# A change to a kernel

A Trainium2 kernel in Tile. Each change is traced through the code before it is run; then its result is given, and at the end why.

## The inputs

From the reference program:

~~~python
kernel_name = 'mk_xattn_ffn_d2_seqx_r4_23f0f0'
~~~

The reference program's inputs, by name, type and shape:

~~~text
x: float32 [2, 1024, 256]
ctx_1024: float32 [2, 64, 256]
L0_xattn_Wq: float32 [256, 512]
L0_xattn_Wk: float32 [256, 512]
L0_xattn_Wv: float32 [256, 512]
L0_xattn_Wo: float32 [512, 256]
L0_xattn_bo: float32 [256]
L0_ffn_W1: float32 [8, 1024, 256]
L0_ffn_b1: float32 [8, 1024]
L0_ffn_W2: float32 [8, 256, 1024]
L0_ffn_b2: float32 [8, 256]
L1_xattn_Wq: float32 [256, 256]
L1_xattn_Wk: float32 [256, 256]
L1_xattn_Wv: float32 [256, 256]
L1_xattn_Wo: float32 [256, 256]
L1_ffn_gamma_x: float32 [256]
L1_ffn_gamma_slot: float32 [256]
L1_ffn_slot_embeds: float32 [8, 128, 256]
L1_ffn_w1: float32 [256, 1024]
L1_ffn_w2: float32 [1024, 256]
~~~

## The kernel

This version passes the check below. Parts that the changes do not touch are left out, as marked.

~~~python
from contextlib import ExitStack
import concourse.bass as bass
import concourse.tile as tile
from concourse import mybir
from concourse.bass import ds, ts
from concourse.masks import make_identity
from concourse._compat import with_exitstack
FP = mybir.dt.float32
AF = mybir.ActivationFunctionType
ALU = mybir.AluOpType
AX = mybir.AxisListType
PSUM = bass.MemoryType.PSUM
P = 128
B = 2
S = 1024
D = 256
DC = D // P
NK = 64
QT = 4
QN = QT * P
NQ = B * S // QN
LN_EPS = 1e-5
RMS_EPS = 1e-12
H0, DH0, WIN, KJ = 8, 64, 4, 16
C0 = H0 * DH0 // P
NBW = B * WIN
NG, FF = 8, 1024
OC = FF // P
GN = B * S // NG
H1, DH1 = 16, 16
C1 = H1 * DH1 // P
NPR = 4
NSLOT = 1024
EC = NSLOT // P
ST = S // P
XW = D + 2
@with_exitstack
def tile_kernel(
    ctx: ExitStack,
    tc: tile.TileContext,
    x: bass.AP,
# ... lines 42 to 55 left out
    slots_in: bass.AP,
    m1: bass.AP,
    m2: bass.AP,
    out: bass.AP,
):
    nc = tc.nc
    const = ctx.enter_context(tc.tile_pool(name="const", bufs=1))
    stat = ctx.enter_context(tc.tile_pool(name="stat", bufs=4))
    psum = ExitStack()
    ps = [
        psum.enter_context(tc.tile_pool(name=f"ps_{i}", bufs=4, space=PSUM)) for i in range(2)
    ]
    def bank(name, side=0):
        return ps[side].tile([P, 512], FP, tag="bank", name=name)
    ident = const.tile([P, P], FP, name="ident")
    make_identity(nc, ident)
    ones = const.tile([P, P], FP, name="ones")
    nc.gpsimd.memset(ones, 1.0)
    p_half = const.tile([P, QT], FP, name="p_half")
    nc.gpsimd.memset(p_half, 0.5)
    m_half = const.tile([P, QT], FP, name="m_half")
    nc.gpsimd.memset(m_half, -0.5)
    xq = [const.tile([P, QT, D], FP, name=f"x{q}") for q in range(NQ)]
    sm_in = const.tile([P, NG * OC + 2 * DC], FP, name="sm_in")
    b1s = sm_in[:, 0 : NG * OC].rearrange("p (g c) -> p g c", g=NG)
    gxs = sm_in[:, NG * OC :].rearrange("p (c k) -> p c k", k=2)
    gx, gs = gxs[:, :, 0], gxs[:, :, 1]
    ggx = const.tile([P, DC], FP, name="ggx")
    parity = const.tile([P, 2], FP, name="parity")
    nc.vector.tensor_reduce(
        parity,
        ident.rearrange("p (hp e d) -> p e hp d", e=2, d=DH1),
        AX.XY,
        ALU.add,
    )
    seT = const.tile([P, DC, NSLOT], FP, name="seT")
    def rows(ap, p=P):
        return ap.rearrange("(c p) n -> p c n", p=p)
    def moments(xt, name):
        st = stat.tile([P, QT, 6], FP, tag="bn", name=f"bn_{name}")
        mv = stat.tile([P, QT, 2], FP, tag="mv", name=f"mv_{name}")
        for t in range(QT):
            nc.vector.bn_stats(st[:, t, :], xt[:, t, :])
            nc.vector.bn_aggr(mv[:, t, :], st[:, t, :])
        rstd = stat.tile([P, QT], FP, tag="rstd", name=f"rstd_{name}")
        nc.gpsimd.tensor_scalar(rstd, mv[:, :, 1], LN_EPS, None, ALU.add)
        nc.gpsimd.tensor_tensor(rstd, rstd, m_half, ALU.pow)
        return mv, rstd
    def transposed(src, dst, name, side=0):
        for c in range(DC):
            pt = bank(f"pt_{name}_{c}", side)
            for t in range(QT):
                nc.tensor.transpose(pt[:, ts(t, P)], src[:, t, ts(c, P)], ident)
            nc.any.tensor_copy(dst[:, c, :], pt)
    with (
        tc.tile_pool(name="w1p", bufs=1, side="right") as w1p,
        tc.tile_pool(name="ln", bufs=2, side="right") as lnp,
    ):
        wq1s = w1p.tile([P, DC, D], FP, name="wq1s")
        wk1s = w1p.tile([P, DC, D], FP, name="wk1s")
        wv1s = w1p.tile([P, DC, D], FP, name="wv1s")
        wo1s = w1p.tile([P, DC, D], FP, name="wo1s")
        se = w1p.tile([P, EC, D], FP, name="se")
        cps = w1p.tile([P, DC * (2 * B + 1) * NK], FP, name="cps")
        ctxd = cps[:, 0 : DC * 2 * B * NK].rearrange("p (c b e s) -> p c b e s", c=DC, b=B, e=2)
        pes = cps[:, DC * 2 * B * NK :].rearrange("p (c s) -> p c s", c=DC)
        def layernorm(xt, name, side=0):
            mv, rstd = moments(xt, name)
            hn = lnp.tile([P, QT, D], FP, tag="hn", name=f"hn_{name}")
            for t in range(QT):
                nc.vector.tensor_scalar(
                    hn[:, t, :], xt[:, t, :], mv[:, t, 0:1], rstd[:, t : t + 1],
                    ALU.subtract, ALU.mult,
                )
            hT = lnp.tile([P, DC, QN], FP, tag="hT", name=f"hT_{name}")
            transposed(hn, hT, name, side)
            return hT
        wide = ExitStack()
        wff = wide.enter_context(tc.tile_pool(name="wff", bufs=3))
        ffc = wide.enter_context(tc.tile_pool(name="ffc", bufs=1))
        weights = {}
        def load_group(g, parts=1):
            w1g = wff.tile([P, OC, D], FP, tag="w1g", name=f"w1g_{g}")
            w2g = wff.tile([P, OC, D], FP, tag="w2g", name=f"w2g_{g}")
            for i in range(parts):
                c = ts(i, OC // parts)
                for t_, w_ in ((w1g, w1), (w2g, w2T)):
                    nc.sync.dma_start(
                        out=t_[:, c, :],
                        in_=w_[g].rearrange("(p c) n -> p c n", c=OC)[:, c, :],
                    )
            weights[g] = (w1g, w2g)
        b2z = ffc.tile([P, NG, D], FP, name="b2z")
        bo_bc = ffc.tile([P, D], FP, name="bo_bc")
        mts, bss = [], []
        def product(g):
# ... lines 152 to 164 left out
            mt = ffc.tile([P, DC, D], FP, name=f"mt_{g}")
# ... lines 166 to 188 left out
        def bias(g):
            pb = bank(f"pbs_{g}", 1)
            nc.tensor.matmul(pb[:, 0:D], lhsT=ones, rhs=b2z[:, g, :], start=True, stop=True)
            bs = ffc.tile([P, D], FP, name=f"bs_{g}")
            nc.any.tensor_copy(bs, pb[:, 0:D])
            bss.append(bs)
        def feed_forward(q):
            hT = layernorm(xq[q], f"f0_{q}")
            for i in range(QN // GN):
                g = q * (QN // GN) + i
                xg = xq[q][:, ts(i, 2), :]
                nc.gpsimd.tensor_tensor(
                    xg, xg, bss[g].unsqueeze(1).to_broadcast([P, 2, D]), ALU.add
                )
                po = bank(f"po_{g}")
                for t in range(2):
                    for dc in range(DC):
                        nc.tensor.matmul(
                            po[:, ts(t, D)],
                            lhsT=hT[:, dc, ds(i * GN + t * P, P)],
                            rhs=mts[g][:, dc, :],
                            start=(dc == 0),
                            stop=(dc == DC - 1),
                        )
                nc.vector.tensor_tensor(
                    xg, xg, po.rearrange("p (t d) -> p t d", t=2), ALU.add
                )
        def load_layer1():
            for t_, s_ in (
                (wk1s, wk1T), (wv1s, wv1T), (wq1s, wq1T), (wo1s, wo1T), (se, slots_in),
            ):
                nc.sync.dma_start(out=t_, in_=rows(s_))
        with tc.tile_pool(name="p0", bufs=1) as p0, tc.tile_pool(name="a0", bufs=2) as a0:
            wk0s = p0.tile([P, DC, H0 * DH0], FP, name="wk0s")
            wv0s = p0.tile([P, DC, H0 * DH0], FP, name="wv0s")
            wq0s = p0.tile([P, C0, D], FP, name="wq0s")
            wo0s = p0.tile([P, C0, D], FP, name="wo0s")
            xr = x.rearrange("(q t p) d -> q p t d", t=QT, p=P)
            nc.scalar.dma_start(out=cps, in_=cp)
            nc.scalar.dma_start(out=sm_in, in_=small)
            nc.scalar.dma_start(out=bo_bc, in_=bo0.partition_broadcast(P))
            nc.gpsimd.memset(b2z, 0.0)
            nc.scalar.dma_start(out=b2z[0:1], in_=b2.unsqueeze(0))
            nc.sync.dma_start(out=wk0s, in_=rows(wk0))
            nc.sync.dma_start(out=wv0s, in_=rows(wv0))
            load_group(0, 4)
            nc.sync.dma_start(out=wq0s, in_=rows(wq0T))
            nc.sync.dma_start(out=xq[0], in_=xr[0])
            load_group(1)
            nc.sync.dma_start(out=wo0s, in_=rows(wo0))
            nc.sync.dma_start(out=xq[1], in_=xr[1])
            load_group(2)
            for q in range(2, NQ):
                nc.sync.dma_start(out=xq[q], in_=xr[q])
            product(0)
            hcT = p0.tile([P, DC, B, NK], FP, name="hcT")
            nc.vector.tensor_tensor(
                hcT,
                ctxd[:, :, :, 0, :],
                pes.unsqueeze(2).to_broadcast([P, DC, B, NK]),
                ALU.add,
            )
            kT = p0.tile([P, C0, P], FP, name="kT")
            vblk = p0.tile([P, C0, NBW, 2, KJ], FP, name="vblk")
            nc.gpsimd.memset(vblk, 0.0)
            nc.gpsimd.tensor_scalar(bo_bc, bo_bc, 1.0 / H0, None, ALU.mult)
            pk = bank("pk0")
            for c in range(C0):
                for dc in range(DC):
                    nc.tensor.matmul(
                        pk[:, ts(c, P)],
                        lhsT=wk0s[:, dc, ts(c, P)],
# ... lines 261 to 282 left out
            wk = p0.tile([P, DC, NBW, H0 * KJ], FP, name="wk")
# ... lines 284 to 300 left out
            vw = p0.tile([P, NBW, D], FP, name="vw")
# ... lines 302 to 318 left out
            def attention0(q):
# ... lines 320 to 330 left out
                NGR = QT * H0
                pscv = psc.rearrange("p (g j) -> p g j", j=KJ)
                mx = stat.tile([P, NGR], FP, tag="mx", name=f"mx_{q}")
                nc.vector.tensor_reduce(mx, pscv, AX.X, ALU.max)
                e_t = a0.tile([P, NGR, KJ], FP, tag="e_t", name=f"e_{q}")
# ... lines 336 to 339 left out
                sm = stat.tile([P, NGR], FP, tag="sm", name=f"sm_{q}")
                nc.vector.tensor_reduce(sm, e_t, AX.X, ALU.add)
                nc.vector.reciprocal(sm, sm)
                at = a0.tile([P, NGR, KJ], FP, tag="at", name=f"at_{q}")
# ... lines 344 to 350 left out
                atT = a0.tile([P, QN], FP, tag="atT", name=f"atT_{q}")
# ... lines 352 to 398 left out
        with (
            tc.tile_pool(name="a1c", bufs=1, side="right") as a1c,
            tc.tile_pool(name="a1", bufs=2, side="right") as a1,
        ):
            def norm_slots():
                sq = a1c.tile([P, D], FP, name="sq")
                sn = a1c.tile([P, EC], FP, name="sn")
                p_half8 = a1c.tile([P, EC], FP, name="p_half8")
                nc.gpsimd.memset(p_half8, 0.5)
                for c in range(EC):
                    nc.scalar.activation(
                        sq, se[:, c, :], AF.Square, accum_out=sn[:, c : c + 1]
                    )
                nc.gpsimd.tensor_tensor(sn, sn, p_half8, ALU.pow)
                nc.vector.tensor_scalar(sn, sn, RMS_EPS, None, ALU.max)
                nc.vector.reciprocal(sn, sn)
                nc.vector.tensor_scalar(sn, sn, float(D) ** 0.5, None, ALU.mult)
                for c in range(EC):
                    nc.vector.tensor_scalar(
                        se[:, c, :], se[:, c, :], sn[:, c : c + 1], None, ALU.mult
                    )
                nc.vector.tensor_tensor(ggx, gx, gs, ALU.mult)
            def turn_slot_rows(dc, h):
                pt = bank(f"pse_{dc}_{h}", 1)
                for c in range(4):
                    nc.tensor.transpose(pt[:, ts(c, P)], se[:, 4 * h + c, ts(dc, P)], ident)
                nc.vector.tensor_scalar(
                    seT[:, dc, ts(h, 512)], pt, ggx[:, dc : dc + 1], None, ALU.mult
                )
            kblk = a1c.tile([P, C1, B, 2, NK], FP, name="kblk")
# ... lines 429 to 447 left out
            vblk1 = a1c.tile([P, B, H1 // 2, 2, DH1], FP, name="vblk1")
# ... lines 449 to 463 left out
            vsum = a1c.tile([P, C1, B], FP, name="vsum")
# ... lines 465 to 482 left out
            def queries(q):
                qTs[q] = a1.tile([P, C1, QN], FP, tag="qT", name=f"qT_{q}")
                for c in range(C1):
                    pq = bank(f"pq_{q}_{c}", 1)
                    for dc in range(DC):
                        nc.tensor.matmul(
                            pq,
                            lhsT=wq1s[:, dc, ts(c, P)],
                            rhs=hTs[q][:, dc, :],
                            start=(dc == 0),
                            stop=(dc == DC - 1),
                        )
                    nc.any.tensor_copy(qTs[q][:, c, :], pq)
            def output(q):
                for i in range(2):
                    pf = bank(f"pf_{q}_{i}", 1)
                    for k in range(2):
                        for c in range(C1):
                            nc.tensor.matmul(
                                pf[:, ts(k, D)],
                                lhsT=oTs[q][:, c, ts(2 * i + k, P)],
                                rhs=wo1s[:, c, :],
                                start=(c == 0),
                                stop=(c == C1 - 1),
                            )
                    xi = xq[q][:, ts(i, 2), :]
                    nc.vector.tensor_tensor(
                        xi, xi, pf.rearrange("p (t d) -> p t d", t=2), ALU.add
                    )
            hTs[0] = layernorm(xq[0], "a1_0", 1)
            queries(0)
            feed_forward(NQ - 1)
            wide.close()
            norm_slots()
            for q in range(NQ):
                b = q * QN // S
                oTs[q] = a1.tile([P, C1, QN], FP, tag="oT", name=f"oT_{q}")
                for c in range(C1):
                    psgs = [bank(f"psg_{q}_{c}_{j}") for j in range(NPR)]
                    for j in range(NPR):
                        r = ds(32 * j, 32)
                        nc.tensor.matmul(
                            psgs[j],
                            lhsT=kblk[r, c, b].rearrange("p e s -> p (e s)"),
                            rhs=qTs[q][r, c, :],
                            start=True,
                            stop=True,
                        )
                    sg = a1.tile([P, NPR, QN], FP, tag="sg", name=f"sg_{q}_{c}")
                    for j in range(NPR):
                        nc.scalar.activation(
                            sg[:, j, :], psgs[j], AF.Tanh, scale=0.5 * DH1**-0.5
                        )
                    if c == 0:
                        if q + 1 < NQ:
                            hTs[q + 1] = layernorm(xq[q + 1], f"a1_{q + 1}", 1)
                        if q > 0:
                            output(q - 1)
                            turn_slot_rows(*divmod(q - 1, 2))
                    elif q + 1 < NQ:
                        queries(q + 1)
                    po = bank(f"poT_{q}_{c}", 1)
                    for j in range(NPR):
                        nc.tensor.matmul(
                            po[ds(32 * j, 32), :],
                            lhsT=vblk1[:, b, NPR * c + j].rearrange("p e d -> p (e d)"),
                            rhs=sg[:, j, :],
                            start=True,
                            stop=True,
                        )
                    nc.vector.tensor_scalar(
                        oTs[q][:, c, :], po, 0.5, vsum[:, c, b : b + 1], ALU.mult, ALU.add
                    )
            turn_slot_rows(1, 1)
            output(NQ - 1)
    psum.close()
    ps = [
        ctx.enter_context(
            tc.tile_pool(name=f"pm_{i}", bufs=n, space=PSUM, reuse_waits="tile")
        )
        for i, n in enumerate((4, 2, 2))
    ]
    outr = out.rearrange("(q t p) d -> q p t d", t=QT, p=P)
    QB = NQ // B
    keep = [
        ctx.enter_context(
            tc.tile_pool(name=f"keep_{b}", bufs=1, side=("left", "right")[b], reuse_waits="tile")
        )
        for b in range(B)
    ]
    slp = ctx.enter_context(
        tc.tile_pool(name="slp", bufs=1, side="right", reuse_waits="tile")
    )
    dsp = ExitStack()
    md = dsp.enter_context(tc.tile_pool(name="md", bufs=1, side="right", reuse_waits="tile"))
    work = ExitStack()
    mw = work.enter_context(tc.tile_pool(name="mw", bufs=2, reuse_waits="tile"))
    ctx.enter_context(tc.manual_schedule(engines={mybir.EngineType.Activation}))
    xhs, xhTs = {}, {}
    lgs = [[None] * ST for _ in range(B)]
    ecTs = [[None] * ST for _ in range(B)]
    ecs, rmaxs, zcs, mTs, mbs = {}, {}, {}, {}, {}
    def copy(engine, dst, src):
        if engine == 0:
            nc.scalar.copy(dst, src)
        else:
            nc.vector.tensor_copy(dst, src)
    def norm_tokens(q):
        mv, rstd = moments(xq[q], f"m_{q}")
        f = stat.tile([P, QT], FP, tag="f", name=f"f_{q}")
        nc.gpsimd.tensor_tensor(f, mv[:, :, 1], p_half, ALU.pow)
        nc.vector.tensor_scalar(f, f, float(D) ** 0.5, None, ALU.mult)
        nc.vector.tensor_tensor(f, f, rstd, ALU.mult)
        nc.vector.tensor_scalar(f, f, RMS_EPS, None, ALU.max)
        nc.vector.reciprocal(f, f)
        nc.vector.tensor_tensor(f, f, rstd, ALU.mult)
        nc.vector.tensor_scalar(f, f, float(D) ** 0.5, None, ALU.mult)
        xh = keep[q // QB].tile([P, QT, XW], FP, name=f"xh_{q}")
        nc.gpsimd.memset(xh[:, :, D:XW], 1.0)
        for t in range(QT):
            nc.vector.tensor_scalar(
                xh[:, t, 0:D], xq[q][:, t, :], mv[:, t, 0:1], f[:, t : t + 1],
                ALU.subtract, ALU.mult,
            )
        xhs[q] = xh
    def turn_tokens(q):
        xhT = mw.tile([P, DC, QN], FP, tag="xhT", name=f"xhT_{q}")
        for c in range(DC):
            pt = bank(f"pt_m_{q}_{c}", 1)
            for t in range(QT):
                nc.tensor.transpose(pt[:, ts(t, P)], xhs[q][:, t, ts(c, P)], ident)
            copy(c, xhT[:, c, :], pt)
        xhTs[q] = xhT
    def logits(b, s):
        q, t = b * QB + s // QT, s % QT
        if s == 0:
            zcs[b] = stat.tile([P, ST], FP, tag="zc", name=f"zc_{b}")
            rmaxs[b] = md.tile([P, NSLOT], FP, tag="rmax", name=f"rmax_{b}")
        lg = keep[b].tile([P, NSLOT], FP, tag=f"lg_{s}", name=f"lg_{b}_{s}")
        lgs[b][s] = lg
        for n in range(NSLOT // 512):
            pl = bank(f"pl_{b}_{s}_{n}", 0)
            for dc in range(DC):
                nc.tensor.matmul(
                    pl,
                    lhsT=xhTs[q][:, dc, ts(t, P)],
                    rhs=seT[:, dc, ts(n, 512)],
                    start=(dc == 0),
                    stop=(dc == DC - 1),
                )
            copy(n, lg[:, ts(n, 512)], pl)
        nm = stat.tile([P, 1], FP, tag="nm", name=f"nm_{b}_{s}")
        nc.vector.tensor_reduce(nm, lg, AX.X, ALU.max, negate=True)
        ec = mw.tile([P, NSLOT], FP, tag="ec", name=f"ec_{b}_{s}", bufs=3)
        nc.scalar.activation(ec, lg, AF.Exp, bias=nm, accum_out=zcs[b][:, s : s + 1])
        ecs[b, s] = ec
        if s > 0:
            nc.vector.tensor_tensor(
                rmaxs[b], lgs[b][0] if s == 1 else rmaxs[b], lg, ALU.max
            )
    def turn(b, s):
        ecT = keep[b].tile([P, EC, P], FP, name=f"ecT_{b}_{s}")
        for c4 in range(EC // 4):
            pe = bank(f"pe_{b}_{s}_{c4}", 1)
            for c in range(4):
                nc.tensor.transpose(pe[:, ts(c, P)], ecs[b, s][:, ts(4 * c4 + c, P)], ident)
            copy(c4, ecT[:, ts(c4, 4), :], pe.rearrange("p (c n) -> p c n", c=4))
        ecTs[b][s] = ecT
    def largest(b):
        mT = stat.tile([P, EC], FP, tag="mT", name=f"mT_{b}")
        for h in range(EC // 4):
            pm = bank(f"pm_{b}_{h}", 2)
            for c in range(4):
                nc.tensor.transpose(pm[:, ts(c, P)], rmaxs[b][:, ts(4 * h + c, P)], ident)
            nc.vector.tensor_reduce(
                mT[:, ts(h, 4)], pm.rearrange("p (c n) -> p c n", c=4), AX.X, ALU.max
            )
        dg = mw.tile([P, EC, P], FP, tag="ec", name=f"dg_{b}", bufs=3)
        nc.vector.tensor_tensor(
            dg,
            ident.unsqueeze(1).to_broadcast([P, EC, P]),
            mT.unsqueeze(2).to_broadcast([P, EC, P]),
            ALU.mult,
        )
        mTs[b] = dg
    def spread(b):
        dgf = mTs[b].rearrange("p c n -> p (c n)")
        mb = md.tile([P, NSLOT], FP, tag="mb", name=f"mb_{b}")
        for n in range(NSLOT // 512):
            pb = bank(f"pb_{b}_{n}", 2)
            nc.tensor.matmul(pb, lhsT=ones, rhs=dgf[:, ts(n, 512)], start=True, stop=True)
            copy(n, mb[:, ts(n, 512)], pb)
        mbs[b] = mb
    def less(b, s):
        nc.gpsimd.tensor_tensor(lgs[b][s], lgs[b][s], mbs[b], ALU.subtract)
    def dispatch(b, s):
        nc.scalar.activation(lgs[b][s], lgs[b][s], AF.Exp)
    slTs, prs, pts, sls, hss = {}, {}, {}, {}, {}
    def gather(b, c):
        pz = bank(f"psl_{b}_{c}", 0)
        for s in range(ST):
            nc.tensor.matmul(
                pz[:, 0:XW],
                lhsT=lgs[b][s][:, ts(c, P)],
                rhs=xhs[b * QB + s // QT][:, s % QT, :],
                start=(s == 0),
                stop=(s == ST - 1),
            )
        rz = stat.tile([P, 1], FP, tag="rz", name=f"rz_{b}_{c}")
        nc.vector.reciprocal(rz, pz[:, D : D + 1])
        sl = m12.tile([P, D], FP, tag="sl", name=f"sl_{b}_{c}", bufs=2)
        nc.vector.tensor_scalar(sl, pz[:, 0:D], rz, None, ALU.mult)
        sls[c] = sl
    def turn_slots(b, c):
        if c % 2 == 0:
            pts[c // 2] = bank(f"pst_{b}_{c // 2}", 1)
        pt = pts[c // 2]
        for dc in range(DC):
            nc.tensor.transpose(
                pt[:, ds(dc * 2 * P + (c % 2) * P, P)], sls[c][:, ts(dc, P)], ident
            )
        if c % 2:
            for dc in range(DC):
                nc.vector.tensor_scalar(
                    slTs[b][:, dc, ds((c // 2) * 2 * P, 2 * P)], pt[:, ts(dc, 2 * P)],
                    gx[:, dc : dc + 1], None, ALU.mult,
                )
    def hidden(b, g, fc):
        ph = bank(f"pmh_{b}_{g}_{fc}", 0)
        for dc in range(DC):
            nc.tensor.matmul(
                ph,
                lhsT=m1s[:, dc, ts(fc, P)],
                rhs=slTs[b][:, dc, ts(g, 512)],
                start=(dc == 0),
                stop=(dc == DC - 1),
            )
        if fc % 2 == 0:
            hss[b, g, fc // 2] = keep[b].tile(
                [P, 2, 512], FP, tag=f"lg_{4 * g + fc // 2}", name=f"mh_{b}_{g}_{fc}"
            )
        nc.scalar.activation(hss[b, g, fc // 2][:, fc % 2, :], ph, AF.Gelu)
    def processed(b, g, c2):
        pp = bank(f"pp_{b}_{g}_{c2}", 2)
        for k in range(2):
            for fc in range(OC):
                nc.tensor.matmul(
                    pp[:, ts(k, D)],
                    lhsT=hss[b, g, fc // 2][:, fc % 2, ts(2 * c2 + k, P)],
                    rhs=m2s[:, fc, :],
                    start=(fc == 0),
                    stop=(fc == OC - 1),
                )
        nc.vector.tensor_copy(
            prs[b][:, ds(4 * g + 2 * c2, 2), :], pp.rearrange("p (k d) -> p k d", k=2)
        )
    def combine(b, s):
        q, t = b * QB + s // QT, s % QT
        pc = bank(f"pc_{b}_{s}", 0)
        for c in range(EC):
            nc.tensor.matmul(
                pc[:, 0:D],
                lhsT=ecTs[b][s][:, c, :],
                rhs=prs[b][:, c, :],
                start=(c == 0),
                stop=(c == EC - 1),
            )
        nc.vector.scalar_tensor_tensor(
            xq[q][:, t, :], pc[:, 0:D], zcs[b][:, s : s + 1], xq[q][:, t, :],
            ALU.mult, ALU.add,
        )
        nc.sync.dma_start(out=outr[q][:, t, :], in_=xq[q][:, t, :])
    LAG = 2
    norm_tokens(0)
    turn_tokens(0)
    for u in range(B * ST + LAG):
        b, s = divmod(u, ST)
        if u >= LAG:
            turn(*divmod(u - LAG, ST))
        if b < B:
            if s % QT == 1:
                q = u // QT + 1
                if q < NQ:
                    norm_tokens(q)
            logits(b, s)
            if s % QT == 2:
                q = u // QT + 1
                if q < NQ:
                    turn_tokens(q)
        v = u - ST
        if v == 1:
            nc.vector.reciprocal(zcs[0], zcs[0])
            largest(0)
        if v == 2:
            spread(0)
        if 2 <= v < 2 + ST:
            less(0, v - 2)
        if 3 <= v < 3 + ST:
            dispatch(0, v - 3)
    dispatch(0, ST - 1)
    nc.vector.reciprocal(zcs[1], zcs[1])
    largest(1)
    spread(1)
    work.close()
    m12 = ctx.enter_context(tc.tile_pool(name="m12", bufs=1, reuse_waits="tile"))
    m1s = m12.tile([P, DC, FF], FP, name="m1s")
    m2s = m12.tile([P, OC, D], FP, name="m2s")
    nc.sync.dma_start(out=m1s, in_=rows(m1))
    nc.sync.dma_start(out=m2s, in_=rows(m2))
    prp = None
    for b in range(B):
        slTs[b] = slp.tile([P, DC, NSLOT], FP, tag="slT", name=f"slT_{b}")
        for c in range(EC):
            gather(b, c)
            if c > 0:
                turn_slots(b, c - 1)
            if b == 0:
                less(1, c)
                if c > 0:
                    dispatch(1, c - 1)
        if b == 0:
            dispatch(1, ST - 1)
            dsp.close()
            prp = ctx.enter_context(
                tc.tile_pool(name="prp", bufs=1, side="right", reuse_waits="tile")
            )
        prs[b] = prp.tile([P, EC, D], FP, tag="pr", name=f"pr_{b}")
        hidden(b, 0, 0)
        turn_slots(b, EC - 1)
        for fc in range(1, OC):
            hidden(b, 0, fc)
        for fc in range(2):
            hidden(b, 1, fc)
        for c2 in range(2):
            processed(b, 0, c2)
        for fc in range(2, OC):
            hidden(b, 1, fc)
        for c2 in range(2):
            processed(b, 1, c2)
        for s in range(ST):
            combine(b, s)
def kernel(**inputs):
    import numpy as _np
    import concourse.bacc as _bacc
    from concourse.bass_utils import run_bass_kernel_spmd as _run
    a = {k: _np.asarray(v) for k, v in inputs.items()}
    pos = _np.arange(NK, dtype=_np.float32)[:, None]
    denom = _np.power(
        _np.float32(10000.0), 2.0 * _np.arange(D // 2, dtype=_np.float32) / _np.float32(D)
# ... lines 832 to 836 left out
    def by_row(t):
        return t.reshape(DC, P, -1).transpose(1, 0, 2).reshape(P, -1)
# ... lines 839 to 863 left out
    for name, v in laid:
        v = _np.ascontiguousarray(v)
        arrays[f"in_{name}_dram"] = v
        args.append(
            nc.dram_tensor(
# ... lines 869 to 871 left out
    args.append(nc.dram_tensor("out_0_dram", (B * S, D), FP, kind="ExternalOutput").ap())
# ... lines 873 to 877 left out
~~~

## The check

Each version is built for the chip and then run in the instruction-level simulator with its race detector on. The run must end, and the outputs must be finite and agree with the reference within bounds. A version can fail by a data race, a semaphore race, a deadlock, NaN or inf, wrong values, a read of memory that it has not written, or a refusal by the build. The simulator fills memory that was never written with NaN and refuses most reads of bytes that still belong to an earlier tile. Tile gives a tile its slot at its first write; tiles of one tag take their slots in the order in which the code first writes them, while other ready work may be reordered; a deadlock over slots is found when the kernel is built.

## Change 1, to the kernel above

~~~diff
--- before.py
+++ after.py
@@ -21,6 +21,7 @@
 NQ = B * S // QN
 LN_EPS = 1e-5
 RMS_EPS = 1e-12
+BIG = 3.4028234e38
 H0, DH0, WIN, KJ = 8, 64, 4, 16
 C0 = H0 * DH0 // P
 NBW = B * WIN
@@ -61,9 +62,8 @@
     nc = tc.nc
     const = ctx.enter_context(tc.tile_pool(name="const", bufs=1))
     stat = ctx.enter_context(tc.tile_pool(name="stat", bufs=4))
-    psum = ExitStack()
     ps = [
-        psum.enter_context(tc.tile_pool(name=f"ps_{i}", bufs=4, space=PSUM)) for i in range(2)
+        ctx.enter_context(tc.tile_pool(name=f"ps_{i}", bufs=4, space=PSUM)) for i in range(2)
     ]
     def bank(name, side=0):
         return ps[side].tile([P, 512], FP, tag="bank", name=name)
@@ -71,6 +71,8 @@
     make_identity(nc, ident)
     ones = const.tile([P, P], FP, name="ones")
     nc.gpsimd.memset(ones, 1.0)
+    zero = const.tile([P, 1], FP, name="zero")
+    nc.gpsimd.memset(zero, 0.0)
     p_half = const.tile([P, QT], FP, name="p_half")
     nc.gpsimd.memset(p_half, 0.5)
     m_half = const.tile([P, QT], FP, name="m_half")
@@ -107,6 +109,199 @@
             for t in range(QT):
                 nc.tensor.transpose(pt[:, ts(t, P)], src[:, t, ts(c, P)], ident)
             nc.any.tensor_copy(dst[:, c, :], pt)
+    outr = out.rearrange("(q t p) d -> q p t d", t=QT, p=P)
+    QB = NQ // B
+    keep, pools = {}, {}
+    def open_pool(name, **kw):
+        pools[name] = ctx.enter_context(
+            tc.tile_pool(name=name, bufs=1, reuse_waits="tile", **kw)
+        )
+        return pools[name]
+    def open_keep(b):
+        keep[b] = open_pool(f"keep_{b}", side=("left", "right")[b])
+    xhs, xhTs = {}, {}
+    lgs = [[None] * ST for _ in range(B)]
+    ecTs = [[None] * ST for _ in range(B)]
+    ecs, rmaxs, zcs, mTs, mbs = {}, {}, {}, {}, {}
+    def copy(engine, dst, src):
+        if engine == 0:
+            nc.scalar.copy(dst, src)
+        else:
+            nc.vector.tensor_copy(dst, src)
+    def norm_tokens(q):
+        mv, rstd = moments(xq[q], f"m_{q}")
+        f = stat.tile([P, QT], FP, tag="f", name=f"f_{q}")
+        nc.gpsimd.tensor_tensor(f, mv[:, :, 1], p_half, ALU.pow)
+        nc.vector.tensor_scalar(f, f, float(D) ** 0.5, None, ALU.mult)
+        nc.vector.tensor_tensor(f, f, rstd, ALU.mult)
+        nc.vector.tensor_scalar(f, f, RMS_EPS, None, ALU.max)
+        nc.vector.reciprocal(f, f)
+        nc.vector.tensor_tensor(f, f, rstd, ALU.mult)
+        nc.vector.tensor_scalar(f, f, float(D) ** 0.5, None, ALU.mult)
+        xh = keep[q // QB].tile([P, QT, XW], FP, name=f"xh_{q}")
+        nc.gpsimd.memset(xh[:, :, D:XW], 1.0)
+        for t in range(QT):
+            nc.vector.tensor_scalar(
+                xh[:, t, 0:D], xq[q][:, t, :], mv[:, t, 0:1], f[:, t : t + 1],
+                ALU.subtract, ALU.mult,
+            )
+        xhs[q] = xh
+    def turn_tokens(q):
+        xhT = pools["mw"].tile([P, DC, QN], FP, tag="xhT", name=f"xhT_{q}", bufs=2)
+        for c in range(DC):
+            pt = bank(f"pt_m_{q}_{c}", 1)
+            for t in range(QT):
+                nc.tensor.transpose(pt[:, ts(t, P)], xhs[q][:, t, ts(c, P)], ident)
+            copy(c, xhT[:, c, :], pt)
+        xhTs[q] = xhT
+    def logits(b, s):
+        q, t = b * QB + s // QT, s % QT
+        if s == 0:
+            zcs[b] = stat.tile([P, ST], FP, tag="zc", name=f"zc_{b}")
+            rmaxs[b] = pools["md"].tile([P, NSLOT], FP, tag="rmax", name=f"rmax_{b}")
+        lg = keep[b].tile([P, NSLOT], FP, tag=f"lg_{s}", name=f"lg_{b}_{s}")
+        lgs[b][s] = lg
+        nm = stat.tile([P, 2], FP, tag="nm", name=f"nm_{b}_{s}")
+        for n in range(NSLOT // 512):
+            pl = bank(f"pl_{b}_{s}_{n}", 0)
+            for dc in range(DC):
+                nc.tensor.matmul(
+                    pl,
+                    lhsT=xhTs[q][:, dc, ts(t, P)],
+                    rhs=seT[:, dc, ts(n, 512)],
+                    start=(dc == 0),
+                    stop=(dc == DC - 1),
+                )
+            nc.vector.tensor_tensor_reduce(
+                lg[:, ts(n, 512)], pl, zero.to_broadcast([P, 512]), -1.0,
+                BIG if n == 0 else nm[:, 0:1], ALU.add, ALU.min, nm[:, n : n + 1],
+            )
+            rm = rmaxs[b][:, ts(n, 512)]
+            if s == 0:
+                nc.scalar.copy(rm, pl)
+            else:
+                nc.vector.tensor_tensor(rm, rm, pl, ALU.max)
+        ec = pools["mw"].tile([P, NSLOT], FP, tag="ec", name=f"ec_{b}_{s}", bufs=3)
+        nc.scalar.activation(
+            ec, lg, AF.Exp, bias=nm[:, 1:2], scale=-1.0, accum_out=zcs[b][:, s : s + 1]
+        )
+        ecs[b, s] = ec
+    def turn(b, s):
+        ecT = keep[b].tile([P, EC, P], FP, name=f"ecT_{b}_{s}")
+        for c4 in range(EC // 4):
+            pe = bank(f"pe_{b}_{s}_{c4}", 1)
+            for c in range(4):
+                nc.tensor.transpose(pe[:, ts(c, P)], ecs[b, s][:, ts(4 * c4 + c, P)], ident)
+            copy(c4, ecT[:, ts(c4, 4), :], pe.rearrange("p (c n) -> p c n", c=4))
+        ecTs[b][s] = ecT
+    def largest(b):
+        mT = stat.tile([P, EC], FP, tag="mT", name=f"mT_{b}")
+        for h in range(EC // 4):
+            pm = bank(f"pm_{b}_{h}", 1)
+            for c in range(4):
+                nc.tensor.transpose(pm[:, ts(c, P)], rmaxs[b][:, ts(4 * h + c, P)], ident)
+            nc.vector.tensor_reduce(
+                mT[:, ts(h, 4)], pm.rearrange("p (c n) -> p c n", c=4), AX.X, ALU.max
+            )
+        dg = pools["mw"].tile([P, EC, P], FP, tag="ec", name=f"dg_{b}", bufs=3)
+        nc.vector.tensor_tensor(
+            dg,
+            ident.unsqueeze(1).to_broadcast([P, EC, P]),
+            mT.unsqueeze(2).to_broadcast([P, EC, P]),
+            ALU.mult,
+        )
+        mTs[b] = dg
+    def spread(b):
+        dgf = mTs[b].rearrange("p c n -> p (c n)")
+        mb = pools["md"].tile([P, NSLOT], FP, tag="mb", name=f"mb_{b}")
+        for n in range(NSLOT // 512):
+            pb = bank(f"pb_{b}_{n}", 1)
+            nc.tensor.matmul(pb, lhsT=ones, rhs=dgf[:, ts(n, 512)], start=True, stop=True)
+            copy(n, mb[:, ts(n, 512)], pb)
+        mbs[b] = mb
+    def less(b, s):
+        nc.gpsimd.tensor_tensor(lgs[b][s], lgs[b][s], mbs[b], ALU.add)
+    def dispatch(b, s):
+        nc.scalar.activation(lgs[b][s], lgs[b][s], AF.Exp, scale=-1.0)
+    slTs, prs, pts, sls, hss, m12s = {}, {}, {}, {}, {}, []
+    def gather(b, c):
+        pz = bank(f"psl_{b}_{c}", 0)
+        for s in range(ST):
+            nc.tensor.matmul(
+                pz[:, 0:XW],
+                lhsT=lgs[b][s][:, ts(c, P)],
+                rhs=xhs[b * QB + s // QT][:, s % QT, :],
+                start=(s == 0),
+                stop=(s == ST - 1),
+            )
+        rz = stat.tile([P, 1], FP, tag="rz", name=f"rz_{b}_{c}")
+        nc.vector.reciprocal(rz, pz[:, D : D + 1])
+        sl = pools["m12"].tile([P, D], FP, tag="sl", name=f"sl_{b}_{c}", bufs=2)
+        nc.vector.tensor_scalar(sl, pz[:, 0:D], rz, None, ALU.mult)
+        sls[c] = sl
+    def turn_slots(b, c):
+        if c % 2 == 0:
+            pts[c // 2] = bank(f"pst_{b}_{c // 2}", 1)
+        pt = pts[c // 2]
+        for dc in range(DC):
+            nc.tensor.transpose(
+                pt[:, ds(dc * 2 * P + (c % 2) * P, P)], sls[c][:, ts(dc, P)], ident
+            )
+        if c % 2:
+            for dc in range(DC):
+                nc.vector.tensor_scalar(
+                    slTs[b][:, dc, ds((c // 2) * 2 * P, 2 * P)], pt[:, ts(dc, 2 * P)],
+                    gx[:, dc : dc + 1], None, ALU.mult,
+                )
+    def hidden(b, g, fc):
+        ph = bank(f"pmh_{b}_{g}_{fc}", 0)
+        for dc in range(DC):
+            nc.tensor.matmul(
+                ph,
+                lhsT=m12s[0][:, dc, ts(fc, P)],
+                rhs=slTs[b][:, dc, ts(g, 512)],
+                start=(dc == 0),
+                stop=(dc == DC - 1),
+            )
+        if fc % 2 == 0:
+            hss[b, g, fc // 2] = keep[b].tile(
+                [P, 2, 512], FP, tag=f"lg_{4 * g + fc // 2}", name=f"mh_{b}_{g}_{fc}"
+            )
+        nc.scalar.activation(hss[b, g, fc // 2][:, fc % 2, :], ph, AF.Gelu)
+    def processed(b, g, c2):
+        pp = bank(f"pp_{b}_{g}_{c2}", 1)
+        for k in range(2):
+            for fc in range(OC):
+                nc.tensor.matmul(
+                    pp[:, ts(k, D)],
+                    lhsT=hss[b, g, fc // 2][:, fc % 2, ts(2 * c2 + k, P)],
+                    rhs=m12s[1][:, fc, :],
+                    start=(fc == 0),
+                    stop=(fc == OC - 1),
+                )
+        if c2 == 0:
+            prs[b, g] = pools["md"].tile(
+                [P, EC // 2, D], FP, tag=("rmax", "mb")[g], name=f"pr_{b}_{g}"
+            )
+        nc.vector.tensor_copy(
+            prs[b, g][:, ts(c2, 2), :], pp.rearrange("p (k d) -> p k d", k=2)
+        )
+    def combine(b, s):
+        q, t = b * QB + s // QT, s % QT
+        pc = bank(f"pc_{b}_{s}", 0)
+        for c in range(EC):
+            nc.tensor.matmul(
+                pc[:, 0:D],
+                lhsT=ecTs[b][s][:, c, :],
+                rhs=prs[b, c // 4][:, c % 4, :],
+                start=(c == 0),
+                stop=(c == EC - 1),
+            )
+        nc.vector.scalar_tensor_tensor(
+            xq[q][:, t, :], pc[:, 0:D], zcs[b][:, s : s + 1], xq[q][:, t, :],
+            ALU.mult, ALU.add,
+        )
+        nc.sync.dma_start(out=outr[q][:, t, :], in_=xq[q][:, t, :])
     with (
         tc.tile_pool(name="w1p", bufs=1, side="right") as w1p,
         tc.tile_pool(name="ln", bufs=2, side="right") as lnp,
@@ -229,11 +424,11 @@
             nc.scalar.dma_start(out=bo_bc, in_=bo0.partition_broadcast(P))
             nc.gpsimd.memset(b2z, 0.0)
             nc.scalar.dma_start(out=b2z[0:1], in_=b2.unsqueeze(0))
+            load_group(0, 4)
             nc.sync.dma_start(out=wk0s, in_=rows(wk0))
+            nc.sync.dma_start(out=xq[0], in_=xr[0])
             nc.sync.dma_start(out=wv0s, in_=rows(wv0))
-            load_group(0, 4)
             nc.sync.dma_start(out=wq0s, in_=rows(wq0T))
-            nc.sync.dma_start(out=xq[0], in_=xr[0])
             load_group(1)
             nc.sync.dma_start(out=wo0s, in_=rows(wo0))
             nc.sync.dma_start(out=xq[1], in_=xr[1])
@@ -513,6 +708,10 @@
             queries(0)
             feed_forward(NQ - 1)
             wide.close()
+            open_keep(0)
+            open_pool("md")
+            work = ExitStack()
+            pools["mw"] = work.enter_context(tc.tile_pool(name="mw", bufs=1, reuse_waits="tile"))
             norm_slots()
             for q in range(NQ):
                 b = q * QN // S
@@ -541,6 +740,12 @@
                             turn_slot_rows(*divmod(q - 1, 2))
                     elif q + 1 < NQ:
                         queries(q + 1)
+                        if q + 2 == NQ:
+                            norm_tokens(0)
+                    else:
+                        turn_slot_rows(1, 1)
+                        turn_tokens(0)
+                        logits(0, 0)
                     po = bank(f"poT_{q}_{c}", 1)
                     for j in range(NPR):
                         nc.tensor.matmul(
@@ -553,209 +758,12 @@
                     nc.vector.tensor_scalar(
                         oTs[q][:, c, :], po, 0.5, vsum[:, c, b : b + 1], ALU.mult, ALU.add
                     )
-            turn_slot_rows(1, 1)
             output(NQ - 1)
-    psum.close()
-    ps = [
-        ctx.enter_context(
-            tc.tile_pool(name=f"pm_{i}", bufs=n, space=PSUM, reuse_waits="tile")
-        )
-        for i, n in enumerate((4, 2, 2))
-    ]
-    outr = out.rearrange("(q t p) d -> q p t d", t=QT, p=P)
-    QB = NQ // B
-    keep = [
-        ctx.enter_context(
-            tc.tile_pool(name=f"keep_{b}", bufs=1, side=("left", "right")[b], reuse_waits="tile")
-        )
-        for b in range(B)
-    ]
-    slp = ctx.enter_context(
-        tc.tile_pool(name="slp", bufs=1, side="right", reuse_waits="tile")
-    )
-    dsp = ExitStack()
-    md = dsp.enter_context(tc.tile_pool(name="md", bufs=1, side="right", reuse_waits="tile"))
-    work = ExitStack()
-    mw = work.enter_context(tc.tile_pool(name="mw", bufs=2, reuse_waits="tile"))
     ctx.enter_context(tc.manual_schedule(engines={mybir.EngineType.Activation}))
-    xhs, xhTs = {}, {}
-    lgs = [[None] * ST for _ in range(B)]
-    ecTs = [[None] * ST for _ in range(B)]
-    ecs, rmaxs, zcs, mTs, mbs = {}, {}, {}, {}, {}
-    def copy(engine, dst, src):
-        if engine == 0:
-            nc.scalar.copy(dst, src)
-        else:
-            nc.vector.tensor_copy(dst, src)
-    def norm_tokens(q):
-        mv, rstd = moments(xq[q], f"m_{q}")
-        f = stat.tile([P, QT], FP, tag="f", name=f"f_{q}")
-        nc.gpsimd.tensor_tensor(f, mv[:, :, 1], p_half, ALU.pow)
-        nc.vector.tensor_scalar(f, f, float(D) ** 0.5, None, ALU.mult)
-        nc.vector.tensor_tensor(f, f, rstd, ALU.mult)
-        nc.vector.tensor_scalar(f, f, RMS_EPS, None, ALU.max)
-        nc.vector.reciprocal(f, f)
-        nc.vector.tensor_tensor(f, f, rstd, ALU.mult)
-        nc.vector.tensor_scalar(f, f, float(D) ** 0.5, None, ALU.mult)
-        xh = keep[q // QB].tile([P, QT, XW], FP, name=f"xh_{q}")
-        nc.gpsimd.memset(xh[:, :, D:XW], 1.0)
-        for t in range(QT):
-            nc.vector.tensor_scalar(
-                xh[:, t, 0:D], xq[q][:, t, :], mv[:, t, 0:1], f[:, t : t + 1],
-                ALU.subtract, ALU.mult,
-            )
-        xhs[q] = xh
-    def turn_tokens(q):
-        xhT = mw.tile([P, DC, QN], FP, tag="xhT", name=f"xhT_{q}")
-        for c in range(DC):
-            pt = bank(f"pt_m_{q}_{c}", 1)
-            for t in range(QT):
-                nc.tensor.transpose(pt[:, ts(t, P)], xhs[q][:, t, ts(c, P)], ident)
-            copy(c, xhT[:, c, :], pt)
-        xhTs[q] = xhT
-    def logits(b, s):
-        q, t = b * QB + s // QT, s % QT
-        if s == 0:
-            zcs[b] = stat.tile([P, ST], FP, tag="zc", name=f"zc_{b}")
-            rmaxs[b] = md.tile([P, NSLOT], FP, tag="rmax", name=f"rmax_{b}")
-        lg = keep[b].tile([P, NSLOT], FP, tag=f"lg_{s}", name=f"lg_{b}_{s}")
-        lgs[b][s] = lg
-        for n in range(NSLOT // 512):
-            pl = bank(f"pl_{b}_{s}_{n}", 0)
-            for dc in range(DC):
-                nc.tensor.matmul(
-                    pl,
-                    lhsT=xhTs[q][:, dc, ts(t, P)],
-                    rhs=seT[:, dc, ts(n, 512)],
-                    start=(dc == 0),
-                    stop=(dc == DC - 1),
-                )
-            copy(n, lg[:, ts(n, 512)], pl)
-        nm = stat.tile([P, 1], FP, tag="nm", name=f"nm_{b}_{s}")
-        nc.vector.tensor_reduce(nm, lg, AX.X, ALU.max, negate=True)
-        ec = mw.tile([P, NSLOT], FP, tag="ec", name=f"ec_{b}_{s}", bufs=3)
-        nc.scalar.activation(ec, lg, AF.Exp, bias=nm, accum_out=zcs[b][:, s : s + 1])
-        ecs[b, s] = ec
-        if s > 0:
-            nc.vector.tensor_tensor(
-                rmaxs[b], lgs[b][0] if s == 1 else rmaxs[b], lg, ALU.max
-            )
-    def turn(b, s):
-        ecT = keep[b].tile([P, EC, P], FP, name=f"ecT_{b}_{s}")
-        for c4 in range(EC // 4):
-            pe = bank(f"pe_{b}_{s}_{c4}", 1)
-            for c in range(4):
-                nc.tensor.transpose(pe[:, ts(c, P)], ecs[b, s][:, ts(4 * c4 + c, P)], ident)
-            copy(c4, ecT[:, ts(c4, 4), :], pe.rearrange("p (c n) -> p c n", c=4))
-        ecTs[b][s] = ecT
-    def largest(b):
-        mT = stat.tile([P, EC], FP, tag="mT", name=f"mT_{b}")
-        for h in range(EC // 4):
-            pm = bank(f"pm_{b}_{h}", 2)
-            for c in range(4):
-                nc.tensor.transpose(pm[:, ts(c, P)], rmaxs[b][:, ts(4 * h + c, P)], ident)
-            nc.vector.tensor_reduce(
-                mT[:, ts(h, 4)], pm.rearrange("p (c n) -> p c n", c=4), AX.X, ALU.max
-            )
-        dg = mw.tile([P, EC, P], FP, tag="ec", name=f"dg_{b}", bufs=3)
-        nc.vector.tensor_tensor(
-            dg,
-            ident.unsqueeze(1).to_broadcast([P, EC, P]),
-            mT.unsqueeze(2).to_broadcast([P, EC, P]),
-            ALU.mult,
-        )
-        mTs[b] = dg
-    def spread(b):
-        dgf = mTs[b].rearrange("p c n -> p (c n)")
-        mb = md.tile([P, NSLOT], FP, tag="mb", name=f"mb_{b}")
-        for n in range(NSLOT // 512):
-            pb = bank(f"pb_{b}_{n}", 2)
-            nc.tensor.matmul(pb, lhsT=ones, rhs=dgf[:, ts(n, 512)], start=True, stop=True)
-            copy(n, mb[:, ts(n, 512)], pb)
-        mbs[b] = mb
-    def less(b, s):
-        nc.gpsimd.tensor_tensor(lgs[b][s], lgs[b][s], mbs[b], ALU.subtract)
-    def dispatch(b, s):
-        nc.scalar.activation(lgs[b][s], lgs[b][s], AF.Exp)
-    slTs, prs, pts, sls, hss = {}, {}, {}, {}, {}
-    def gather(b, c):
-        pz = bank(f"psl_{b}_{c}", 0)
-        for s in range(ST):
-            nc.tensor.matmul(
-                pz[:, 0:XW],
-                lhsT=lgs[b][s][:, ts(c, P)],
-                rhs=xhs[b * QB + s // QT][:, s % QT, :],
-                start=(s == 0),
-                stop=(s == ST - 1),
-            )
-        rz = stat.tile([P, 1], FP, tag="rz", name=f"rz_{b}_{c}")
-        nc.vector.reciprocal(rz, pz[:, D : D + 1])
-        sl = m12.tile([P, D], FP, tag="sl", name=f"sl_{b}_{c}", bufs=2)
-        nc.vector.tensor_scalar(sl, pz[:, 0:D], rz, None, ALU.mult)
-        sls[c] = sl
-    def turn_slots(b, c):
-        if c % 2 == 0:
-            pts[c // 2] = bank(f"pst_{b}_{c // 2}", 1)
-        pt = pts[c // 2]
-        for dc in range(DC):
-            nc.tensor.transpose(
-                pt[:, ds(dc * 2 * P + (c % 2) * P, P)], sls[c][:, ts(dc, P)], ident
-            )
-        if c % 2:
-            for dc in range(DC):
-                nc.vector.tensor_scalar(
-                    slTs[b][:, dc, ds((c // 2) * 2 * P, 2 * P)], pt[:, ts(dc, 2 * P)],
-                    gx[:, dc : dc + 1], None, ALU.mult,
-                )
-    def hidden(b, g, fc):
-        ph = bank(f"pmh_{b}_{g}_{fc}", 0)
-        for dc in range(DC):
-            nc.tensor.matmul(
-                ph,
-                lhsT=m1s[:, dc, ts(fc, P)],
-                rhs=slTs[b][:, dc, ts(g, 512)],
-                start=(dc == 0),
-                stop=(dc == DC - 1),
-            )
-        if fc % 2 == 0:
-            hss[b, g, fc // 2] = keep[b].tile(
-                [P, 2, 512], FP, tag=f"lg_{4 * g + fc // 2}", name=f"mh_{b}_{g}_{fc}"
-            )
-        nc.scalar.activation(hss[b, g, fc // 2][:, fc % 2, :], ph, AF.Gelu)
-    def processed(b, g, c2):
-        pp = bank(f"pp_{b}_{g}_{c2}", 2)
-        for k in range(2):
-            for fc in range(OC):
-                nc.tensor.matmul(
-                    pp[:, ts(k, D)],
-                    lhsT=hss[b, g, fc // 2][:, fc % 2, ts(2 * c2 + k, P)],
-                    rhs=m2s[:, fc, :],
-                    start=(fc == 0),
-                    stop=(fc == OC - 1),
-                )
-        nc.vector.tensor_copy(
-            prs[b][:, ds(4 * g + 2 * c2, 2), :], pp.rearrange("p (k d) -> p k d", k=2)
-        )
-    def combine(b, s):
-        q, t = b * QB + s // QT, s % QT
-        pc = bank(f"pc_{b}_{s}", 0)
-        for c in range(EC):
-            nc.tensor.matmul(
-                pc[:, 0:D],
-                lhsT=ecTs[b][s][:, c, :],
-                rhs=prs[b][:, c, :],
-                start=(c == 0),
-                stop=(c == EC - 1),
-            )
-        nc.vector.scalar_tensor_tensor(
-            xq[q][:, t, :], pc[:, 0:D], zcs[b][:, s : s + 1], xq[q][:, t, :],
-            ALU.mult, ALU.add,
-        )
-        nc.sync.dma_start(out=outr[q][:, t, :], in_=xq[q][:, t, :])
+    open_keep(1)
+    open_pool("slp", side="right")
     LAG = 2
-    norm_tokens(0)
-    turn_tokens(0)
-    for u in range(B * ST + LAG):
+    for u in range(1, B * ST + LAG):
         b, s = divmod(u, ST)
         if u >= LAG:
             turn(*divmod(u - LAG, ST))
@@ -784,14 +792,15 @@
     largest(1)
     spread(1)
     work.close()
-    m12 = ctx.enter_context(tc.tile_pool(name="m12", bufs=1, reuse_waits="tile"))
-    m1s = m12.tile([P, DC, FF], FP, name="m1s")
-    m2s = m12.tile([P, OC, D], FP, name="m2s")
-    nc.sync.dma_start(out=m1s, in_=rows(m1))
-    nc.sync.dma_start(out=m2s, in_=rows(m2))
-    prp = None
+    m12 = open_pool("m12")
+    m12s += [
+        m12.tile([P, DC, FF], FP, name="m1s"),
+        m12.tile([P, OC, D], FP, name="m2s"),
+    ]
+    for t_, s_ in zip(m12s, (m1, m2)):
+        nc.sync.dma_start(out=t_, in_=rows(s_))
     for b in range(B):
-        slTs[b] = slp.tile([P, DC, NSLOT], FP, tag="slT", name=f"slT_{b}")
+        slTs[b] = pools["slp"].tile([P, DC, NSLOT], FP, tag="slT", name=f"slT_{b}")
         for c in range(EC):
             gather(b, c)
             if c > 0:
@@ -802,11 +811,6 @@
                     dispatch(1, c - 1)
         if b == 0:
             dispatch(1, ST - 1)
-            dsp.close()
-            prp = ctx.enter_context(
-                tc.tile_pool(name="prp", bufs=1, side="right", reuse_waits="tile")
-            )
-        prs[b] = prp.tile([P, EC, D], FP, tag="pr", name=f"pr_{b}")
         hidden(b, 0, 0)
         turn_slots(b, EC - 1)
         for fc in range(1, OC):
~~~

### Trace

1. The hunks, in order.
   - `BIG` is added.
   - PSUM stays `ps_0` and `ps_1`, four banks each, until the end; the `pm_i` pools (4, 2, 2) go.
   - `zero` is a new [P, 1] tile.
   - The last phase's helpers move up. `logits`, `less`, `dispatch` and `processed` are rewritten, side 2 becomes side 1, and `prs` is split into halves under tags `rmax` and `mb`.
   - Loads are reordered.
   - `keep_0`, `md`, `mw` open on the left after `wide.close()`.
   - `norm_tokens(0)`, `turn_slot_rows(1, 1)`, `turn_tokens(0)`, `logits(0, 0)` enter the layer-1 loop.
   - `keep_1` and `slp` open later, the token loop starts at 1, and `prp` goes.

2. Signs in `logits`. The call gives `lg = (pl + 0) * -1`, with a running `ALU.min` from `BIG`, then from `nm[:, 0:1]`. So `nm[:, 0]` is minus the first half's maximum and `nm[:, 1]` minus the row's. Exp gets `scale=-1.0, bias=nm[:, 1:2]`: exp(l - max). `rmaxs` holds +l from `pl`. `less` gives -l + mb, and `dispatch` with scale -1 gives exp(l - mb). Both softmaxes keep their old values. `BIG` is below the fp32 maximum, so no inf is seeded.

3. Operand legality. One tensor input is PSUM (`pl`) and the other, `zero`, is SBUF. The Trainium skill allows VectorE at most one PSUM tensor input, so this is within the rule. `zero` is memset on GpSimd before any use. Does the second call read `nm[:, 0:1]` before it is written? The first call writes it, and Tile tracks that read-after-write. The Trainium skill does not describe this particular instruction's scale order; the argument names and the consumers agree on the reading above.

4. Data for the early calls. With NQ = 4, `output(0)` runs at q=1, c=0. `norm_tokens(0)` runs at q=2, c=1, so `xq[0]` is final. Slot rows turn as (0,0), (0,1), (1,0) at q=1, 2, 3 with c=0, and (1,1) at q=3, c=1 directly before `logits(0, 0)`. All of `seT` is written before it is read. `norm_tokens(3)` comes at u=9, after `output(3)`. `turn_tokens(1)` at u=2 precedes its use at u=4. The loop from u=1 skips only `logits(0, 0)`, already done.

5. Pool nesting. The left stack is const, stat, then wide, which closes before `keep_0`, `md`, `mw`. `work.close()` pops `mw`, the top, and `m12` follows. The right side closes a1, a1c, ln, w1p before `keep_1` and `slp`. The order is last-in-first-out on each side.

6. Space at the fullest point of the token loop, with 32-byte rounding:
   - const: 26016 + 32 for `zero` = 26048.
   - stat, printed tags: 2304; `nm` grows from 4 to 8 bytes, inside its padding.
   - each keep: xh 2 x 4128, lg 8 x 4096, ecT 8 x 4096 = 73792; two make 147584.
   - slp 8192, md 8192, mw 2 x 4096 + 3 x 4096 = 20480.

   The sum is 212800 against about 208 KiB. The old form held the same minus 32. It fits on the printed tiles, narrowly. In the layer-1 loop, left is 26048 + 2304 + 73792 + 8192 + 20480 = 130816. Right is w1p 18944, ln 16384, a1 32768 and about 5.2 KB of printed a1c: about 204 KB, some 8.8 KB free, with some a1c lines left out. At the end `m12` needs 18432, less than `mw`.

7. Is there a slot deadlock on `rmax`, with one buffer? At u=8 `logits(1, 0)` first writes `rmax_1` by `nc.scalar.copy(rm, pl)`, and ScalarE is now in manual order. `rmax_0` is last read by the transposes in `largest(0)` at u=9, later in the code. ScalarE therefore stops at this copy until those transposes have run. What do they need?
   - The final `rmax_0`: VectorE maxima at u=7, which need no later ScalarE work.
   - Side-1 banks in order: pe_0_6_0, pe_0_6_1 (u=8, before the copy), pe_0_7_0, pe_0_7_1, pm_0_0, pm_0_1. With four slots, pm_0_0 and pm_0_1 can take those that pe_0_6_0 and pe_0_6_1 leave free. Those were evacuated by a ScalarE copy ahead of the stopped one and by a VectorE copy.

   pe_0_7_0 does wait for a ScalarE copy behind the stopped one, but pm does not use its slot. So both transposes can issue, `rmax_0` is released, and ScalarE continues. TensorE and VectorE are not manual, so work that waits on the stopped copy (the `rm` maxima of `logits(1, 1)`) can be passed over. With slots taken in strict rotation, one fewer side-1 bank would have closed the cycle.

8. Other slots around it. pl_1_0_0, pl_1_0_1, pl_1_1_0, pl_1_1_1 fill side 0 while ScalarE waits, and pm does not use side 0. `ec`, three buffers: dg_0 follows ec_8 and ec_9 and takes ec_7's slot, read by `turn(0, 7)` at the start of u=9. ec_10 takes ec_8's slot, read at u=10. dg_0 is read by `spread(0)` at u=10. `dg_0` does wait for ec_1_0 and ec_1_1, but it does not gate the release of `rmax_0`. `nm` has four buffers and its reads come in order.

9. `mb` and `pr`. mb_1 comes after `less(0, 7)` at u=17. pr_0_0 takes `rmax` after `largest(1)`; pr_0_1 takes `mb` after `less(1, 7)`. pr_1_* follow all `combine(0, s)` reads. The sizes match: 4 x 256 against 1024. Each half has four blocks, and `prs[b, c // 4][:, c % 4, :]` reads those that c2 = 0 and 1 wrote.

10. PSUM for the merged side 1. `pts` stays open across a gather, which is side 0; its two halves are separate transposes, with no accumulation. At q=3, c=1, pl waits for psg banks that Tanh frees, and po comes after the turn banks, which evacuate at once. Tile orders the bank accesses.

11. Loads. Reordering on the sync queue adds no slot wait: three groups, three buffers. `product` is partly left out, but its inputs are still loaded before its call.

12. Forecast: no fault is established. The riskiest new access is the manual ScalarE copy into `rmax_1`; the two side-1 slots left free by pe_0_6_* close it. The remaining risks are the narrow space margin and how the builder treats a manual engine that waits for later code. A pass is expected.

Verdict before the run: it passes the check (chance of passing: 73 in 100).

### Result

The version passed the check.

## Why change 1 passed

A near version read memory that it had not written, or went out of bounds:

~~~text
RuntimeError: Attempt to read data for sbuf tensor seT_88 (id: 18) accessed memory that's uninitialized
~~~

From that version to this one:

~~~diff
--- before.py
+++ after.py
@@ -744,4 +744,5 @@
                             norm_tokens(0)
                     else:
+                        turn_slot_rows(1, 1)
                         turn_tokens(0)
                         logits(0, 0)
@@ -758,5 +759,4 @@
                         oTs[q][:, c, :], po, 0.5, vsum[:, c, b : b + 1], ALU.mult, ALU.add
                     )
-            turn_slot_rows(1, 1)
             output(NQ - 1)
     ctx.enter_context(tc.manual_schedule(engines={mybir.EngineType.Activation}))
~~~

The easiest place to break is the new early `logits(0, 0)` at q=3, c=1. Its matmuls read `rhs=seT[:, dc, ts(n, 512)]` for both `dc` and both `n`, so they need all four blocks of `seT`.

`turn_slot_rows(*divmod(q - 1, 2))` writes (0,0), (0,1) and (1,0) at q=1, 2 and 3 with c=0. The fourth block, `seT[:, 1, 512:1024]`, comes only from `turn_slot_rows(1, 1)`. The passing version puts that call directly before `turn_tokens(0)` and `logits(0, 0)`, so Tile records the read as depending on the write.

In the near version the call stood after the loop, just before `output(NQ - 1)`. The matmul of `logits(0, 0)` with dc=1, n=1 then came earlier in the code than the block's only write. Tile can make a read wait only for a write that precedes it in the code, so no wait could supply the data. The message names tensor `seT_88` as uninitialized. It does not name the instruction; that matmul is the likely reader, since the other three blocks were already written.

In the kernel before the change the late call was safe, because every `logits` came after it. The rule rests on Tile's dependency tracking in code order and the simulator's uninitialized-read check shown by the message.

On a chip. No chip run of this version is shown, and a pass in the simulator leaves that open.

The trace in hindsight. The forecast was right. Step 4 decided it: it lists the three turns at q=1, 2, 3 and places (1,1) "directly before `logits(0, 0)`". "Directly before" is loose: `turn_tokens(0)` stands between those two calls. The recounts agree: 26048 for const, 2304 for the printed stat tags, 73792 per keep, 212800 in all against about 208 KiB.

Step 12 ranked the ScalarE copy into `rmax_1` as riskiest; the near run shows that the order of the `seT` write was a break that actually occurred. The pass settles for the build and simulator that the space fits and that the manual ScalarE order does not deadlock. A side 1 with one fewer bank is not run, so step 7's claim that it "would have closed the cycle" is unproven; it assumes that the slots are taken in strict rotation. Step 6 rested partly on left-out a1c lines, and step 11 on the left-out part of `product`.

To carry over. When a consumer is moved into an earlier loop, list every block of the tensor that it reads and check that each block's write, including one left as a tail call after the loop, now stands before it in the code.
